# A change to a kernel

A Trainium2 kernel in raw Bass. Each change is traced through the code before it is run; then its result is given, and at the end why.

## The inputs

The reference program's inputs, by name, type and shape:

~~~text
L0_attn_x: float32 [8, 256, 128]
L0_attn_norm_w: float32 [128]
L0_attn_in_proj_w: float32 [772, 128]
L0_attn_conv_w: float32 [256, 4]
L0_attn_conv_b: float32 [256]
L0_attn_A_log: float32 [4]
L0_attn_D: float32 [4]
L0_attn_dt_bias: float32 [4]
L0_attn_out_proj_w: float32 [128, 256]
L0_ffn_norm_gamma: float32 [128]
L0_ffn_slot_norm_gamma: float32 [128]
L0_ffn_slot_embeds: float32 [8, 64, 128]
L0_ffn_w1: float32 [8, 128, 512]
L0_ffn_b1: float32 [8, 512]
L0_ffn_w2: float32 [8, 512, 128]
L0_ffn_b2: float32 [8, 128]
L0_c: float32 [8, 128]
L0_wmod: float32 [128, 768]
~~~

## The kernel

This version passes the check below. Parts that the changes do not touch are left out, as marked.

~~~python
import concourse.bass as bass
from concourse import mybir
from contextlib import ExitStack
def kernel_body(
    nc: bass.Bass,
    x: bass.AP,
    norm_w: bass.AP,
    in_proj_w: bass.AP,
    conv_w: bass.AP,
    conv_b: bass.AP,
    A_log: bass.AP,
    D: bass.AP,
    dt_bias: bass.AP,
    out_proj_w: bass.AP,
    norm_gamma: bass.AP,
    slot_norm_gamma: bass.AP,
    slot_embeds: bass.AP,
    w1: bass.AP,
    b1: bass.AP,
    w2: bass.AP,
    b2: bass.AP,
# ... lines 22 to 24 left out
):
# ... lines 26 to 29 left out
    B, L, DM = x.shape
    H = A_log.shape[0]
    DI = out_proj_w.shape[1]
    HD = DI // H
    TAPS = conv_w.shape[1]
    E, S, _ = slot_embeds.shape
    HID = w1.shape[2]
    P = 128
    CT = DI // P
    NT = L // P
    SL = E * S
    MT = SL // P
    HC = HID // P
    BP = 2
    TP = BP * NT
    W = BP * L
    LN_EPS, RMS_EPS, NORM_FLOOR = 1e-5, 1e-6, 1e-12
    ROWS = in_proj_w.shape[0]
    ROW_BLOCKS = ROWS // P
    Z0, X0, B0, C0 = 0, DI, 2 * DI, 2 * DI + P
    DT0 = 2 * DI + 2 * P
# ... lines 51 to 54 left out
    with ctx:
        def sb(name, shape, dt=fp32):
            return ctx.enter_context(nc.sbuf_tensor(name, shape, dt))
        per_pass = {}
        def sem(name, count=1):
            per_pass[name] = count
            return name, [ctx.enter_context(nc.semaphore(f"{name}_{j}")) for j in range(2)]
# ... lines 62 to 69 left out
        ident = sb("ident", [P, P])
        ident_b = sb("ident_b", [P, P], bf16)
        neg_ident = sb("neg_ident", [P, P], fp16)
        ones_sq = sb("ones_sq", [P, P])
# ... lines 74 to 76 left out
        eo = sb("eo", [P, B, MT, P + 1])
        as_loaded = eo[:, :, :, :].rearrange("p b m d -> p (b m d)")
        w_nat = as_loaded[:, 0:ROW_BLOCKS * P].rearrange("p (n d) -> p n d", n=ROW_BLOCKS)
        wmod_sb = as_loaded[:, ROW_BLOCKS * P:(ROW_BLOCKS + 6) * P]
        se_nat = as_loaded[:, (ROW_BLOCKS + 6) * P:(ROW_BLOCKS + 6 + MT) * P].rearrange("p (n d) -> p n d", n=MT)
        wo_nat = as_loaded[:, (ROW_BLOCKS + 6 + MT) * P:(ROW_BLOCKS + 6 + MT + CT) * P]
        se_sq = as_loaded[:, (ROW_BLOCKS + 6 + MT + CT) * P:(ROW_BLOCKS + 7 + MT + CT) * P]
        spare = as_loaded[:, (ROW_BLOCKS + 7 + MT + CT) * P:(ROW_BLOCKS + 7 + MT + 2 * CT + 2 * BP * CT) * P]
        spare = spare.rearrange("p (n k d) -> p n k d", k=CT, d=P)
        diag_d = spare[:, 0, :, :]
        wo_gated = [spare[:, 1 + BP * j:1 + BP * (j + 1), :, :] for j in range(2)]
        dt_nat = sb("dt_nat", [H, P])
        winT = sb("winT", [P, ROWS])
        woT = sb("woT", [P, CT, P])
        se_ss = sb("se_ss", [P, MT])
        se_r = sb("se_r", [P, MT])
        snT = sb("snT", [P, SL])
        convw = sb("convw", [P, CT, TAPS])
        d_col = sb("d_col", [P, CT])
        blk = sb("blk", [P, 2, H])
        dtb_row = sb("dtb_row", [P, H])
        expA_row = sb("expA_row", [P, H])
        expA_t = sb("expA_t", [P, H])
        RB1, RB2 = 0, E * HC
        RCB = RB2 + E
        RNW = RCB + CT
        RG, RSG = RNW + 1, RNW + 2
        VR = RSG + 1
        vec_nat = sb("vec_nat", [VR, P])
        vecT = sb("vecT", [P, VR])
        c_nat = sb("c_nat", [B, P])
        cT = sb("cT", [P, B])
        cs = sb("cs", [P, B])
        cs_t = sb("cs_t", [P, B])
        g_all = sb("g_all", [P, 1])
        gbT = sb("gbT", [P, B])
        mod_rows = sb("mod_rows", [B, 6, P])
        sgn_T = sb("sgn_T", [P, B])
        sgn_r = sb("sgn_r", [B, P])
        slotsT = sb("slotsT", [P, E, B, S])
        x1tok = sb("x1tok", [P, B * NT, P])
        combT = sb("combT", [P, B, MT, L])
# ... lines 119 to 127 left out
        mods_bc = two("mods_bc", [P, BP, 5, P])
        xntok = two("xntok", [P, TP, P])
        xnT = two("xnT", [P, W])
        zsT = two("zsT", [P, CT, W])
        xcT = two("xcT", [P, CT, W])
        xhT = two("xhT", [P, CT, W])
        BT = two("BT", [P, W])
        CTr = two("CTr", [P, W])
        dv = two("dv", [P, 8, TP * H])
        Q = two("Q", [P, TP, P], bf16)
        ksm = two("ksm", [P, W], bf16)
        rsm = two("rsm", [P, H, W], bf16)
        gm = two("gm", [P, BP, 3, P])
        seg_e = two("seg_e", [P, 3, 512])
        seg_m = two("seg_m", [P, 3, 512])
        xn2tok = two("xn2tok", [P, TP, P + 1])
        rmax = two("rmax", [P, NT])
        cmax = two("cmax", [P, MT])
        rshift = two("rshift", [P, NT], fp16)
        cshift = two("cshift", [P, MT], fp16)
        rcs = two("rcs", [P, MT])
        lt_sb = [t[:, 0:NT, :] for t in seg_e]
        e_disp = [t[:, 0:NT, :] for t in seg_m]
        dtx = [t[:, :, :].rearrange("p k t -> p (k t)").rearrange("p (t c) -> p t c", t=TP) for t in xcT]
# ... lines 152 to 160 stand in the diff
        s_act0 = ctx.enter_context(nc.semaphore("s_act0"))
        s_ready = ctx.enter_context(nc.semaphore("s_ready"))
        s_mod = ctx.enter_context(nc.semaphore("s_mod"))
        s_eo_ones = ctx.enter_context(nc.semaphore("s_eo_ones"))
        x_in = sem("x_in", 16)
        mods_in = sem("mods_in", 16 * BP)
        var_done = sem("var_done")
        root_done = sem("root_done", 2)
        h_done = sem("h_done")
# ... lines 170 to 224 left out
        w2_sb = two("w2_sb", [P, HC, P])
        act_h = [zsT[0], zsT[1]], [xcT[0], xcT[1]]
        eoT = seg_e[0][:, 0:2, :].rearrange("p a (b e s) -> p (a b) e s", e=2, s=S)
        w1_in = sem("w1_in", 16)
        w2_in = sem("w2_in", 16)
        hid_ps = sem("hid_ps", HC)
        gelu_done = sem("gelu_done", HC)
# ... lines 232 to 235 left out
        cb_done = sem("cb_done")
        comb_out_ps = sem("comb_out_ps", NT)
        y_out = sem("y_out")
        y_sent = sem("y_sent", 16)
        rden_done = ctx.enter_context(nc.semaphore("rden_done"))
        rden = two("rden", [P, NT])
        cbuf = xhT
        yout = xin
        mod_dram = nc.dram_tensor("mod_dram", (B, 6 * P), fp32, kind="Internal").ap()
# ... lines 245 to 259 stand in the diff
        def pipeline(eng, visits, once=()):
            todo = sorted([(p + UNIT_AT[j + 2 * it], n, j, it) for n, (p, _) in enumerate(visits)
                           for it in range(PASSES) for j in range(2)]
                          + [(p, n, None, None) for n, (p, _) in enumerate(once)])
            for _, n, j, it in todo:
                if j is None:
                    once[n][1]()
                    continue
                visits[n][1](j, it)
        def of_batch(bi):
# ... lines 270 to 272 left out
        block = ctx.enter_context(nc.Block())
        @block.sync
        def _(sp):
            x_v = x.rearrange("b (n p) d -> p (b n) d", p=P)
            out_v = out.rearrange("b (n p) d -> p (b n) d", p=P)
            def load_x(j, it):
                sp.dma_start(xin[j][:, :, :], x_v[:, bass.ds(it * 2 * TP + j * TP, TP), :]).then_inc(x_in[1][j], 16)
            sp.dma_start(c_nat[:, :], c).then_inc(s_c, 16)
            load_x(0, 0)
            sp.dma_start(w_nat[:, :, :],
# ... lines 283 to 299 stand in the diff
            sp.dma_start(expA_row[:, :],
                         A_log.rearrange("(o h) -> o h", o=1).broadcast_to((P, H))).then_inc(s_small, 16)
# ... lines 302 to 307 stand in the diff
                    sp.dma_start(mods_bc[j][:, bi, m0:5, :].rearrange("p m d -> p (m d)"),
                                 mod_dram[bass.ds(it * 2 * BP + (j * BP + bi), 1), m0 * P:5 * P].broadcast_to((P, (5 - m0) * P))
                                 ).then_inc(mods_in[1][j], 16)
            sp.wait_ge(s_dve0, DVE_GATED)
            sp.dma_start(mod_dram, mod_rows[:, :, :].rearrange("b m d -> b (m d)")).then_inc(s_mod, 16)
            sp.wait_ge(s_mod, 16)
            for j in range(2):
                load_mods(j, 0)
            def next_x(j, it):
                if it == 0:
                    return
                wait_before(sp, basis_done, j, it)
                load_x(j, it)
            def next_mods(j, it):
                if it == 0:
                    return
                wait_before(sp, h2_done, j, it)
                load_mods(j, it)
            def send_parts(j, it):
                wait(sp, ksm_done, j, it)
                if j == 1 and it == 0:
                    sp.wait_ge(s_act0, ACT_RSM)
                wait_before(sp, y_ps, j, it)
                sp.dma_start(rsm[j][0:3, :, :], ksm[j][PART_ROW:PART_ROW + 3 * H, :]).then_inc(rsm_in[1][j], 16)
            pipeline(sp, [(17.06, next_x), (27.7, next_mods), (77.23, send_parts)])
            def load_w(j, it):
                sp.dma_start(w1_sb[j][:, :], w1[bass.ds(it * 2 + j, 1), :, :].rearrange("o d h -> d (o h)")
                             ).then_inc(w1_in[1][j], 16)
                sp.dma_start(w2_sb[j][:, :, :],
# ... lines 337 to 340 left out
            for it in range(E // 2 - 1):
                for j in range(2):
                    wait(sp, hid_ps, j, it)
                    wait(sp, eoT_ps, j, it)
                    load_w(j, it + 1)
            for it in range(B // 2):
                for j in range(2):
                    wait(sp, y_out, j, it)
                    sp.dma_start(out_v[:, bass.ds((it * 2 + j) * NT, NT), :],
                                 yout[j][:, 0:NT, :]).then_inc(y_sent[1][j], 16)
            for j in range(2):
                wait(sp, y_sent, j, B // 2 - 1)
        @block.gpsimd
        def _(pool):
            nc.gpsimd.memset(ones_sq[:, :], 1.0).then_inc(s_pool, 1)
            pool.wait_ge(s_pool, 1)
            nc.gpsimd.affine_select(out=ident[:, :], in_=ones_sq[:, :], compare_op=ALU.is_equal, fill=0.0, base=0,
                                    pattern=[[1, P]], channel_multiplier=-1).then_inc(s_pool, 1)
            nc.gpsimd.affine_select(out=causal[:, :], in_=ones_sq[:, :], compare_op=ALU.is_ge, fill=0.0, base=0,
                                    pattern=[[1, P]], channel_multiplier=-1).then_inc(s_pool, 1)
            nc.gpsimd.memset(neg_half[:, :], -0.5).then_inc(s_pool, 1)
            nc.gpsimd.memset(future[:, :], 0.0).then_inc(s_pool, 1)
            for j in range(2):
                nc.gpsimd.memset(Q[j][:, :, 0:3], -1.0).then_inc(s_pool, 1)
                nc.gpsimd.memset(Q[j][:, :, 3:P], 0.0).then_inc(s_pool, 1)
                nc.gpsimd.memset(xn2tok[j][:, :, P:P + 1], 1.0).then_inc(s_pool, 1)
            pool.wait_ge(s_pool, 11)
            nc.gpsimd.tensor_copy(ident_b[:, :], ident[:, :]).then_inc(s_pool, 1)
            nc.gpsimd.tensor_single_scalar(neg_ident[:, :], ident[:, :], -SHIFT, ALU.mult).then_inc(s_pool, 1)
            nc.gpsimd.affine_select(out=future[:, :], in_=future[:, :], compare_op=ALU.is_ge, fill=-1e30, base=0,
                                    pattern=[[1, P]], channel_multiplier=-1).then_inc(s_pool, 1)
            nc.gpsimd.tensor_tensor(blk[:, 0, :], ident[:, PART_ROW:PART_ROW + H],
                                    ident[:, PART_ROW + H:PART_ROW + 2 * H], ALU.add).then_inc(s_pool, 1)
            pool.wait_ge(s_pool, 15)
            nc.gpsimd.tensor_tensor(blk[:, 1, :], blk[:, 0, :],
                                    ident[:, PART_ROW + 2 * H:PART_ROW + 3 * H], ALU.add).then_inc(s_pool, 1)
            def slot_roots():
                pool.wait_ge(s_act0, ACT_SE)
                nc.gpsimd.tensor_scalar(se_r[:, :], se_ss[:, :], NORM_FLOOR ** 2 / DM, None, ALU.max).then_inc(s_pool, 1)
                pool.wait_ge(s_pool, POOL_ALL + 1)
                nc.gpsimd.tensor_tensor(se_r[:, :], se_r[:, :], neg_half[:, 0:MT], ALU.pow).then_inc(s_pool, 1)
            def inverse_root(kind, done, own, ready, src, k, tiles):
                def visit(j, it):
                    wait(pool, done, j, it, k)
                    nc.gpsimd.tensor_scalar(root[j][:, tiles], src(j)[:, tiles],
                                            (LN_EPS, RMS_EPS, NORM_FLOOR ** 2 / DM)[kind], None,
# ... lines 387 to 396 left out
            def add_basis(j, it):
                wait(pool, h_done, j, it)
                wait(pool, mods_in, j, it)
                for bi in range(BP):
                    t = slice(bi * NT, (bi + 1) * NT)
                    q = nc.gpsimd.tensor_tensor(basis[j][:, t, :], hh[j][:, t, :],
                                                mods_bc[j][:, bi, 2, :].unsqueeze(1).broadcast_to((P, NT, P)), ALU.mult)
# ... lines 404 to 409 left out
            def gate_weights(j, it):
                if it == 0:
                    pool.wait_ge(s_act0, ACT_WO)
                wait_before(pool, o_ps, j, it)
                for bi in range(BP):
                    q = nc.gpsimd.tensor_tensor(wo_gated[j][:, bi, :, :], woT[:, :, :],
                                                mods_bc[j][:, bi, 2, :].unsqueeze(1).broadcast_to((P, CT, P)), ALU.mult)
                q.then_inc(basis_done[1][j], 1)
            var_root1 = inverse_root(0, var_done, pool_own, root_done, variances, 1, slice(0, TP))
# ... lines 419 to 425 stand in the diff
        @block.tensor
        def _(pe):
            def mm(o, lhsT, rhs, start=True, stop=True):
                return nc.tensor.matmul(o, lhsT, rhs, start=start, stop=stop)
            pe.wait_ge(s_pool, POOL_IDENT)
            pe.wait_ge(s_c, 16)
# ... lines 432 to 459 stand in the diff
            def t_slot_embeds():
                pe.wait_ge(s_act0, ACT_SE_UNIT)
                for m in range(MT):
                    q = nc.tensor.transpose(bank[4][:, tile_cols(m)], se_nat[:, m, :], ident[:, :])
                q.then_inc(s_pe0, 1)
            pe.wait_ge(s_pool, POOL_ALL)
            def t_xn(j, it):
                wait(pe, xn_done, j, it)
                wait_before(pe, comb_done, j, it)
                if j == 1 and it == 0:
                    pe.wait_ge(s_act0, ACT_WO)
                for t in range(TP):
                    q = nc.tensor.transpose(bank[4 * j + 3][:, tile_cols(t)], xntok[j][:, t, 0:P], ident[:, :])
                q.then_inc(xnT_ps[1][j], 1)
            def t_xn2(bi):
                def visit(j, it):
                    wait(pe, xn2_done, j, it, bi + 1)
                    for n in range(NT):
                        q = nc.tensor.transpose(bank[4 * j + bi][:, L + n * P:L + (n + 1) * P],
                                                xn2tok[j][:, bi * NT + n, 0:P], ident[:, :])
                    q.then_inc(xn2T_ps[1][j], 1)
                return visit
            def project1(j, it):
                b0, b1, b2, b3 = bank[4 * j:4 * j + 4]
                wait(pe, xnT_done, j, it)
                if it == 0:
                    pe.wait_ge(s_act0, (ACT_WIN, ACT_SN)[j])
                for t in range(TP):
                    q = mm(b3[:, t * H:(t + 1) * H], xnT[j][:, tile_cols(t)], winT[:, DT0:ROWS])
                q.then_inc(proj_ps[1][j], 1)
                wait_before(pe, slots_done, j, it)
                mm(b0[:, :], winT[:, X0:X0 + P], xnT[j][:, :]).then_inc(proj_ps[1][j], 1)
                mm(b1[:, :], winT[:, X0 + P:X0 + 2 * P], xnT[j][:, :]).then_inc(proj_ps[1][j], 1)
                wait_before(pe, slotsT_done, j, it)
                mm(b2[:, :], winT[:, B0:B0 + P], xnT[j][:, :]).then_inc(proj_ps[1][j], 1)
            def project2(j, it):
                wait(pe, nabs_done, j, it)
                mm(bank[4 * j + 3][:, :], winT[:, C0:C0 + P], xnT[j][:, :]).then_inc(proj_ps[1][j], 1)
                wait(pe, xbc_done, j, it, 3)
                mm(bank[4 * j + 2][:, :], winT[:, Z0:Z0 + P], xnT[j][:, :]).then_inc(z_ps[1][j], 1)
            def project3(j, it):
                wait(pe, xbc_done, j, it, 4)
                mm(bank[4 * j + 3][:, :], winT[:, Z0 + P:Z0 + 2 * P], xnT[j][:, :]).then_inc(z_ps[1][j], 1)
            def scores(j, it):
                wait(pe, xbc_done, j, it)
                for bi in range(BP):
# ... lines 506 to 508 left out
                    mm(o[:, 0:L], BT[j][:, t0:t0 + P], CTr[j][:, t0:t0 + L])
                    mm(o[:, L:L + P], BT[j][:, t0 + P:t0 + L], CTr[j][:, t0 + P:t0 + L]).then_inc(g_ps[1][j], 1)
            def running_sums(j, it):
# ... lines 512 to 514 left out
                mm(o[:, 0:TP * H], causal[:, :], dv[j][:, WD, :], stop=False)
                w4 = dv[j][:, WD, :].rearrange("p (b n h) -> p b n h", b=BP, n=NT)
                o4 = o[:, 0:TP * H].rearrange("p (b n h) -> p b n h", b=BP, n=NT)
                mm(o4[:, :, 1, :], ones_sq[:, :], w4[:, :, 0, :], start=False).then_inc(cum_ps[1][j], 1)
            def part_rows(j, it):
                wait(pe, parts_done, j, it)
                o = bank[4 * j + 2][:, :].bitcast(bf16)
                for t in range(TP):
                    q = nc.tensor.transpose(o[:, tile_cols(t)], Q[j][:, t, :], ident_b[:, :])
                q.then_inc(parts_ps[1][j], 1)
            def t_xh(j, it):
                for bi in range(BP):
                    wait(pe, g_done, j, it, bi + 1)
                    wait(pe, silu_done, j, it, 4)
                    for n in range(NT):
                        for k in range(CT):
                            t = bi * NT + n
                            q = nc.tensor.transpose(bank[4 * j + bi][:, tile_cols(n * CT + k)],
                                                    xhT[j][:, k, tile_cols(t)], ident[:, :])
                    q.then_inc(xht_ps[1][j], 1)
            def segment(f):
                def visit(j, it):
# ... lines 537 to 545 left out
                    if g < 2:
                        mm(o[:, :], ksm[j][:, bi * L:bi * L + P],
                           rsm[j][:, 2 * g:2 * g + 2, bi * L:(bi + 1) * L], stop=False)
                        mm(o[:, :].rearrange("p (h t) -> p h t", h=2)[:, :, 0:P], ident_b[:, :],
                           future[:, :].unsqueeze(1).broadcast_to((P, 2, P)), start=False).then_inc(seg_ps[1][j], 1)
                    else:
                        mm(o[:, :], ksm[j][:, bi * L + P:bi * L + L],
                           rsm[j][:, :, bi * L + P:(bi + 1) * L], stop=False)
                        mm(o[:, :].rearrange("p (h t) -> p h t", h=H), ident_b[:, :],
                           future[:, :].unsqueeze(1).broadcast_to((P, H, P)), start=False).then_inc(seg_ps[1][j], 1)
                return visit
            def y_of(bi):
                def visit(j, it):
                    wait(pe, dtx_done, j, it, bi + 1)
                    for k in range(CT):
                        mm(bank[4 * j + bi][:, k * L:(k + 1) * L], diag_d[:, k, :], xhT[j][:, k, bi * L:(bi + 1) * L],
# ... lines 562 to 564 left out
                        for h in (2 * k, 2 * k + 1):
                            o = bank[4 * j + bi][(h % 2) * HD:(h % 2 + 1) * HD, k * L:(k + 1) * L]
                            mm(o, dtx[j][:, bi * NT, h * HD:(h + 1) * HD],
                               seg_m[j][:, k, (h % 2) * L:(h % 2 + 1) * L], start=False, stop=False)
                            q = mm(o[:, P:L], dtx[j][:, bi * NT + 1, h * HD:(h + 1) * HD],
# ... lines 570 to 572 left out
            def project_out(bi):
                def visit(j, it):
                    wait(pe, yg_done, j, it, bi + 1)
                    wait(pe, basis_done, j, it)
                    for n in range(NT):
                        t = bi * NT + n
                        for k in range(CT):
                            q = mm(bank[4 * j + bi][:, tile_cols(n)], xhT[j][:, k, tile_cols(t)], wo_gated[j][:, bi, k, :],
                                   start=k == 0, stop=k == CT - 1)
# ... lines 582 to 587 left out
            def logits(bi):
                def visit(j, it):
# ... lines 590 to 594 left out
                    for n in range(NT):
                        mm(by_token(j, bi, n)[:, :], xn2T[j][:, tile_cols(bi * NT + n)],
                           snT[:, :]).then_inc(lt_ps[1][j], 1)
                return visit
            def t_logits(bi):
                def visit(j, it):
# ... lines 601 to 605 left out
                    for m in range(MT):
                        o = by_slot(j, bi, m // 2)
                        for n in range(NT):
                            at = (m % 2) * L + n * P
                            q = nc.tensor.matmul(o[:, at:at + P], lt_sb[j][:, n, tile_cols(m)], ident[:, :],
                                                 is_transpose=True, start=at == 0, stop=at == 512 - P,
                                                 skip_group_check=True)
# ... lines 613 to 615 left out
            def shifts(bi):
                def visit(j, it):
                    wait(pe, rshift_done, j, it, bi + 1)
                    wait(pe, cshift_done, j, it, bi + 1)
                    for n in range(NT):
                        for m in range(MT):
                            q = nc.tensor.matmul(by_token(j, bi, n)[:, tile_cols(m)],
                                                 cshift[j][:, m:m + 1].broadcast_to((P, P)), neg_ident[:, :],
                                                 start=False, stop=True, skip_group_check=True)
                        q.then_inc(shift_ps[1][j], 1)
                    for m2 in range(2):
                        for n in range(NT):
                            q = nc.tensor.matmul(by_slot(j, bi, m2)[:, :].rearrange("p (m t) -> p m t", m=2)[:, :, tile_cols(n)],
                                                 rshift[j][:, n:n + 1].broadcast_to((P, P)),
                                                 neg_ident[:, :].unsqueeze(1).broadcast_to((P, 2, P)),
                                                 start=False, stop=True, skip_group_check=True)
                        q.then_inc(shift_ps[1][j], 1)
                return visit
            def fill_slots(bi):
                def visit(j, it):
                    wait(pe, disp_done, j, it, 2 * bi + 2)
                    for m in range(MT):
                        o = by_token(j, bi, m // 2)[:, (m % 2) * (P + 1):(m % 2 + 1) * (P + 1)]
                        for n in range(NT):
                            q = mm(o, e_disp[j][:, n, tile_cols(m)], xn2tok[j][:, bi * NT + n, :],
# ... lines 641 to 644 left out
            def t_slots(bi):
                def visit(j, it):
                    wait(pe, slots_done, j, it, bi + 1)
                    wait(pe, comb_done, j, it, 2 * bi + 2)
                    for m in range(MT):
                        q = nc.tensor.transpose(bank[4 * j + 2][:, tile_cols(m)], slots[j][:, m, :], ident[:, :])
                    q.then_inc(slotsT_ps[1][j], 1)
                return visit
            visits = [(-11.85, t_xn), (-8.25, project1), (-5.29, project2), (4.92, project3), (7.52, scores),
                      (7.54, running_sums), (17.64, part_rows), (17.66, t_xh), (25.92, segment(0)),
                      (25.94, segment(1)), (29.71, segment(2)), (30.48, segment(3)), (33.47, y_of(0)),
                      (34.7, segment(4)), (36.12, segment(5)), (36.97, project_out(0)), (40.29, y_of(1)),
                      (42.61, project_out(1)), (47.75, t_xn2(0)), (50.67, logits(0)), (50.69, t_xn2(1)),
# ... lines 658 to 664 stand in the diff
                for j in range(2):
                    wait(pe, w1_in, j, it)
                    for k in range(HC):
                        if j == 0:
                            wait_before(pe, gelu_done, 1, it)
                        else:
                            wait(pe, gelu_done, 0, it, k + 1)
                        mm(bank[k][:, :], w1_sb[j][:, tile_cols(k)],
                           slotsT[:, bass.ds(it * 2 + j, 1), :, :].rearrange("p e b s -> p (e b s)")
                           ).then_inc(hid_ps[1][j], 1)
            def outputs(it):
                for j in range(2):
# ... lines 677 to 679 left out
                    for k in range(HC):
                        q = mm(bank[4 + j][:, :], w2_sb[j][:, k, :], act_h[j][k // 2][:, k % 2, :],
                               start=k == 0, stop=k == HC - 1)
                    q.then_inc(eoT_ps[1][j], 1)
            def t_outputs(it):
# ... lines 685 to 688 left out
                for b in range(B):
                    q = nc.tensor.transpose(bank[6 + b // 4][:, tile_cols(b % 4)],
                                            eoT[:, b, :, :].rearrange("p e s -> p (e s)"), ident[:, :])
# ... lines 692 to 695 left out
            for it in range(E // 2 - 1):
# ... lines 697 to 699 left out
            t_outputs(E // 2 - 1)
            pe.wait_ge(eo_done, E)
            pe.wait_ge(s_eo_ones, 1)
            for it in range(B // 2):
                for j in range(2):
                    wait(pe, cb_done, j, it)
                    wait_before(pe, y_out, j, it)
                    for n in range(NT):
                        for m in range(MT):
                            q = mm(bank[2 * j + n][:, 0:P + 1], cbuf[j][:, m // 2, (m % 2) * L + n * P:(m % 2) * L + n * P + P],
                                   eo[:, bass.ds(it * 2 + j, 1), m, :].rearrange("p b d -> p (b d)"),
                                   start=m == 0, stop=m == MT - 1)
                        q.then_inc(comb_out_ps[1][j], 1)
        @block.scalar
        def _(act):
            A = nc.scalar.activation
            act.dma_start(wmod_sb[:, 0:2 * P], wmod[:, 0:2 * P]).then_inc(s_wmod, 16)
# ... lines 717 to 733 stand in the diff
                w = vecT[:, RNW:RNW + 1]
                A(winT[:, 0:512], bank[1][:, :], ACT.Identity, scale=w).then_inc(s_act0, 1)
                A(winT[:, 512:ROWS], bank[2][:, 0:ROWS - 512], ACT.Identity, scale=w).then_inc(s_act0, 1)
            def unit_slots():
                act.wait_ge(s_pool, POOL_SE)
                for m in range(MT):
                    q = A(se_nat[:, m, :], se_nat[:, m, :], ACT.Identity, scale=se_r[:, m:m + 1])
                q.then_inc(s_act0, 1)
            def copy_wo():
                act.wait_ge(s_pe0, PE_WO)
                A(woT[:, :, :], bank[7][:, 0:CT * P].rearrange("p (k d) -> p k d", k=CT), ACT.Copy).then_inc(s_act0, 1)
            def copy_sn():
                act.wait_ge(s_dve0, DVE_G)
                act.wait_ge(s_pe0, PE_SE)
                A(snT[:, :], bank[4][:, :], ACT.Identity, scale=g_all[:, :]).then_inc(s_act0, 1)
            def small_rows():
                act.wait_ge(s_small, N_SMALL)
                A(expA_t[:, :], expA_row[:, :], ACT.Exp)
                for k in range(CT):
                    A(diag_d[:, k, :], ident[:, :], ACT.Identity, scale=d_col[:, k:k + 1])
            def mods(j, it, bi):
                return bass.ds(it * 2 * BP + j * BP + bi, 1)
            def squares(j, unused, tiles):
                for t in tiles:
                    q = A(unused[:, t, 0:P], hh[j][:, t, :], ACT.Square, scale=float(DM) ** -0.5,
                          accum_out=ms[j][:, t:t + 1])
# ... lines 760 to 768 left out
            def copy_xnT(j, it):
                wait(act, xnT_ps, j, it)
                A(xnT[j][:, :], bank[4 * j + 3][:, :], ACT.Copy).then_inc(xnT_done[1][j], 1)
            def copy_xn2T(bi):
                def visit(j, it):
                    wait(act, xn2T_ps, j, it, bi + 1)
                    A(xn2T[j][:, bi * L:(bi + 1) * L], bank[4 * j + bi][:, L:2 * L], ACT.Copy
                      ).then_inc(xn2T_done[1][j], 1)
                return visit
            def first_tap(j, it):
                for k in range(CT):
                    wait(act, proj_ps, j, it, k + 2)
                    A(xcT[j][:, k, :], bank[4 * j + k][:, :], ACT.Identity, bias=vecT[:, RCB + k:RCB + k + 1],
                      scale=convw[:, k, TAPS - 1:TAPS]).then_inc(xbc_done[1][j], 1)
                wait(act, proj_ps, j, it, 4)
                A(BT[j][:, :], bank[4 * j + 2][:, :], ACT.Copy).then_inc(xbc_done[1][j], 1)
            def exp_dt(j, it):
                wait(act, nabs_done, j, it)
                A(dv[j][:, EDT, :], dv[j][:, NABS, :], ACT.Exp).then_inc(edt_done[1][j], 1)
            def copy_c(j, it):
                wait(act, proj_ps, j, it, 5)
                A(CTr[j][:, :], bank[4 * j + 3][:, :], ACT.Copy).then_inc(xbc_done[1][j], 1)
            def silu_z(k):
                def visit(j, it):
                    wait(act, z_ps, j, it, k + 1)
                    A(zsT[j][:, k, :], bank[4 * j + 2 + k][:, :], ACT.Silu).then_inc(silu_done[1][j], 1)
                return visit
            def silu_x(k):
                def visit(j, it):
                    wait(act, conv_done, j, it, k + 1)
                    A(xhT[j][:, k, :], xcT[j][:, k, :], ACT.Silu).then_inc(silu_done[1][j], 1)
                return visit
            def copy_scores(j, it):
                for bi in range(BP):
                    wait(act, g_ps, j, it, bi + 1)
                    A(gm[j][:, bi, :, :].rearrange("p n t -> p (n t)"), bank[4 * j + bi][:, 0:3 * P], ACT.Copy
                      ).then_inc(g_done[1][j], 1)
            def copy_parts(j, it):
                wait(act, parts_ps, j, it)
                A(ksm[j][:, :], bank[4 * j + 2][:, :].bitcast(bf16)[:, 0:W], ACT.Copy).then_inc(ksm_done[1][j], 1)
            def decay(f):
                def visit(j, it):
# ... lines 811 to 813 left out
                    A(seg_e[j][:, f % 3, :], bank[4 * j + 2 + f % 2][:, :], ACT.Exp).then_inc(seg_done[1][j], 1)
                return visit
            def copy_logits(bi):
                def visit(j, it):
                    for n in range(NT):
                        wait(act, lt_ps, j, it, 2 * bi + n + 1)
                        A(lt_sb[j][:, n, :], bank[4 * j + (2, 0)[bi] + n][:, :], ACT.Copy).then_inc(lt_done[1][j], 1)
                return visit
            def exps(bi):
                def visit(j, it):
                    for n in range(NT):
                        wait(act, shift_ps, j, it, 4 * bi + n + 1)
                        A(e_disp[j][:, n, :], bank[4 * j + (2, 0)[bi] + n][:, :], ACT.Exp).then_inc(disp_done[1][j], 1)
                    for m2 in range(2):
                        wait(act, shift_ps, j, it, 4 * bi + NT + m2 + 1)
                        A(combT[:, mods(j, it, bi), 2 * m2:2 * m2 + 2, :].rearrange("p b m t -> p (b m t)"),
                          bank[4 * j + (0, 2)[bi] + m2][:, :], ACT.Exp).then_inc(comb_done[1][j], 1)
                return visit
            def copy_slotsT(bi):
                def visit(j, it):
                    wait(act, slotsT_ps, j, it, bi + 1)
                    A(slotsT[:, :, mods(j, it, bi), :].rearrange("p e b s -> p e (b s)"),
                      bank[4 * j + 2][:, :].rearrange("p (e s) -> p e s", e=E),
                      ACT.Identity, scale=vecT[:, RG:RG + 1]).then_inc(slotsT_done[1][j], 1)
                return visit
            visits = [(-22.63, mean_squares1), (-5.87, copy_xnT), (-2.21, exp_dt), (-2, first_tap),
                      (-1.06, copy_c), (3.2, silu_z(0)), (3.3, silu_z(1)), (3.4, silu_x(0)), (3.5, silu_x(1)), (8.26, copy_scores),
                      (8.28, copy_parts), (32.39, decay(0)), (32.41, decay(1)), (34, decay(2)),
                      (37.07, decay(3)), (40.7, decay(4)), (40.72, decay(5)), (44.99, mean_squares2(0)),
# ... lines 843 to 849 stand in the diff
                  combT[:, bass.ds(it * 2 + j, 1), :, :].rearrange("p b m t -> p (b m t)"), ACT.Copy
                  ).then_inc(cb_done[1][j], 1)
            def gelus(it):
                for j in range(2):
                    for k in range(HC):
                        wait(act, hid_ps, j, it, k + 1)
                        wait_before(act, eoT_ps, j, it)
                        A(act_h[j][k // 2][:, k % 2, :], bank[k][:, :], ACT.Gelu,
                          bias=vecT[:, bass.ds(it * 2 * HC + (RB1 + j * HC + k), 1)]).then_inc(gelu_done[1][j], 1)
            def copy_eo(it):
                for g in range(2):
                    act.wait_ge(eo_ps, it * 2 + (g + 1))
                    A(eo[:, 4 * g:4 * g + 4, bass.ds(it, 1), 0:P].rearrange("p b m d -> p b (m d)"),
# ... lines 863 to 866 left out
            for it in range(E // 2 - 1):
                gelus(it + 1)
                copy_eo(it)
            copy_eo(E // 2 - 1)
            for it in range(B // 2 - 1):
# ... lines 872 to 875 left out
        def _(dve):
# ... lines 877 to 882 left out
            dve.wait_ge(s_pe0, PE_C)
            step0(V.tensor_copy(cT[:, :], bank[0][:, P:P + B]))
            assert n0[0] == DVE_C
            dve.wait_ge(s_act0, ACT_TANH)
            step0(V.scalar_tensor_tensor(cs[:, :], cs_t[:, :], 1.0, cT[:, :], ALU.add, ALU.mult))
            step0(V.tensor_scalar(cs[:, :], cs[:, :], 0.5, None, ALU.mult))
# ... lines 889 to 918 left out
            def vectors():
                dve.wait_ge(s_pe0, PE_VEC)
                step0(V.tensor_copy(vecT[:, :], bank[0][:, 0:VR]))
                assert n0[0] == DVE_VEC
                step0(V.tensor_tensor(g_all[:, :], vecT[:, RG:RG + 1], vecT[:, RSG:RSG + 1], ALU.mult))
# ... lines 924 to 930 left out
            def rows_of_mods():
                dve.wait_ge(s_pe0, PE_ROWS)
                for g, o in ((0, bank[7]), (1, bank[4])):
                    q = V.tensor_copy(mod_rows[:, 3 * g:3 * g + 3, :], o[0:B, 0:3 * P].rearrange("b (m d) -> b m d", m=3))
                step0(q)
                step0(V.tensor_copy(gbT[:, :], bank[7][:, 3 * P:3 * P + B]))
# ... lines 937 to 939 left out
            def gate_columns():
                gate_of(gbT[:, :], sgn_T[:, :])
                dve.wait_ge(s_small, N_SMALL)
                dve.wait_ge(s_pool, POOL_ALL)
# ... lines 944 to 959 left out
            def centre1(j, it):
                if it:
                    wait(dve, mods_in, j, it)
                else:
                    dve.wait_ge(s_pe0, PE_MOD[j])
                wait(dve, var_done, j, it)
                centre(j, it, 0, range(BP), own_norm1)
            def modulate1(j, it):
                wait(dve, root_done, j, it, 1)
                modulation(j, it, 0, range(BP)).then_inc(h_done[1][j], 1)
# ... lines 970 to 986 left out
            def dt_in(j, it):
                wait(dve, proj_ps, j, it, 1)
                d = dv[j]
                step(j, it, V.tensor_tensor(d[:, VV, :].rearrange("p (t h) -> p t h", h=H),
                                            bank[4 * j + 3][:, 0:TP * H].rearrange("p (t h) -> p t h", h=H),
                                            dtb_row[:, :].unsqueeze(1).broadcast_to((P, TP, H)), ALU.add))
                V.scalar_tensor_tensor(d[:, NABS, :], d[:, VV, :], -1.0, d[:, VV, :], ALU.mult, ALU.min
                                       ).then_inc(nabs_done[1][j], 1)
            def softplus_steps(j, it):
# ... lines 996 to 1007 left out
                V.scalar_tensor_tensor(d[:, WD, :].rearrange("p (t h) -> p t h", h=H),
                                       d[:, DTH, :].rearrange("p (t h) -> p t h", h=H), 1.0,
                                       expA_t[:, :].unsqueeze(1).broadcast_to((P, TP, H)), ALU.mult, ALU.mult
                                       ).then_inc(w_done[1][j], 1)
            def conv_steps(j, it):
                for k in range(CT):
                    wait(dve, xbc_done, j, it, k + 1)
                    acc = xcT[j][:, k, :].rearrange("p (b t) -> p b t", b=BP)
                    src = bank[4 * j + k][:, :].rearrange("p (b t) -> p b t", b=BP)
                    for back in range(1, TAPS):
                        q = V.scalar_tensor_tensor(acc[:, :, back:L], src[:, :, 0:L - back],
# ... lines 1019 to 1043 left out
            def parts(j, it):
                wait(dve, cum_ps, j, it)
                cum = bank[4 * j + 2][:, 0:TP * H].rearrange("p (t h) -> p t h", h=H)
                r = dv[j][:, PP, :].rearrange("p (t h) -> p t h", h=H)
                def part(i):
                    return Q[j][:, :, PART_ROW + i * H:PART_ROW + (i + 1) * H]
# ... lines 1050 to 1054 left out
            def dt_times_x(j, it):
                for bi in range(BP):
                    wait(dve, xht_ps, j, it, bi + 1)
                    V.tensor_tensor(
                        dtx[j][:, bi * NT:(bi + 1) * NT, :].rearrange("p t (h d) -> p (t h) d", h=H),
                        bank[4 * j + bi][:, :].rearrange("p (g d) -> p g d", d=HD),
                        dv[j][:, DTH, bi * NT * H:(bi + 1) * NT * H].unsqueeze(2).broadcast_to((P, NT * H, HD)),
                        ALU.mult).then_inc(dtx_done[1][j], 1)
            def weigh(f):
                def visit(j, it):
# ... lines 1065 to 1070 left out
                    else:
                        n, s = H, gm[j][:, bi, 2, :]
                    w = 512 // n
                    V.tensor_tensor(seg_m[j][:, g, :].rearrange("p (h t) -> p h t", h=n),
                                    seg_e[j][:, g, :].rearrange("p (h t) -> p h t", h=n),
                                    s.unsqueeze(1).broadcast_to((P, n, w)), ALU.mult).then_inc(m_done[1][j], 1)
                return visit
            def gate(bi):
                def visit(j, it):
                    wait(dve, y_ps, j, it, bi + 1)
                    v = (slice(None), slice(None), slice(bi * L, (bi + 1) * L))
                    V.tensor_tensor(xhT[j][v], bank[4 * j + bi][:, :].rearrange("p (k t) -> p k t", k=CT), zsT[j][v],
# ... lines 1083 to 1109 left out
            def norm_slots(bi):
                def visit(j, it):
# ... lines 1112 to 1116 left out
                    for m2 in range(2):
                        q = V.tensor_tensor(slots[j][:, 2 * m2:2 * m2 + 2, :], ps[m2][:, :, 0:P],
                                            rcs[j][:, 2 * m2:2 * m2 + 2].unsqueeze(2).broadcast_to((P, 2, P)), ALU.mult)
                    q.then_inc(slots_done[1][j], 1)
                return visit
            visits = [(-37.62, statistics1), (-35.75, centre1), (-34.13, modulate1), (-6.46, unit1),
                      (-1.93, dt_in), (0.56, conv_and_softplus), (21.7, parts),
                      (29.03, dt_times_x), (29.94, weigh(0)), (30.3, weigh(1)),
                      (32.61, weigh(2)), (36.36, gate(0)), (36.65, weigh(3)), (38.62, weigh(4)),
                      (38.64, weigh(5)), (38.86, x1(0)), (38.94, statistics2(0)), (42.02, modulate2(0)),
                      (42.71, gate(1)), (43.77, x1(1)), (43.79, statistics2(1)), (47.33, modulate2(1)),
# ... lines 1128 to 1134 stand in the diff
                    if it:
                        dve.wait_ge(eo_ps, it * 2)
                    V.scalar_tensor_tensor(eoT[:, :, j, :], bank[4 + j][:, :].rearrange("p (b s) -> p b s", b=B),
                                           vecT[:, bass.ds(it * 2 + (RB2 + j), 1)],
                                           gbT[:, :].unsqueeze(2).broadcast_to((P, B, S)), ALU.add, ALU.mult
                                           ).then_inc(eoT_done[1][j], 1)
            for it in range(B // 2):
                for j in range(2):
                    wait_before(dve, y_sent, j, it)
                    for n in range(NT):
# ... lines 1145 to 1173 left out
~~~

## The check

Each version is built for the chip and then run in the instruction-level simulator with its race detector on. The run must end, and the outputs must be finite and agree with the reference within bounds. A version can fail by a data race, a semaphore race, a deadlock, NaN or inf, wrong values, a read of memory that it has not written, or a refusal by the build. The simulator fills memory that was never written with NaN and refuses most reads of bytes that still belong to an earlier tile.

## Change 1, to the kernel above

~~~diff
--- before.py
+++ after.py
@@ -152,9 +152,9 @@
         xn2T = CTr
         slots = [t[:, :].rearrange("p (m d) -> p m d", m=MT) for t in BT]
         bank = [ctx.enter_context(nc.psum_tensor(f"bank{i}", [P, 512], fp32)) for i in range(8)]
-        s_c, s_vec, s_wmod, s_wmod_b, s_w, s_wo, s_se, s_small = [
+        s_c, s_vec, s_wmod, s_wmod_b, s_w, s_dt, s_wo, s_se, s_small = [
             ctx.enter_context(nc.semaphore(n))
-            for n in ("s_c", "s_vec", "s_wmod", "s_wmod_b", "s_w", "s_wo", "s_se", "s_small")]
+            for n in ("s_c", "s_vec", "s_wmod", "s_wmod_b", "s_w", "s_dt", "s_wo", "s_se", "s_small")]
         s_pool = ctx.enter_context(nc.semaphore("s_pool"))
         s_pe0 = ctx.enter_context(nc.semaphore("s_pe0"))
         s_dve0 = ctx.enter_context(nc.semaphore("s_dve0"))
@@ -245,15 +245,15 @@
         PASSES = B // (2 * BP)
         UNIT_AT = [0.0, 4.04, 91.03, 95.07]
         VV, NABS, EDT, U, U2, PP, DTH, WD = range(8)
-        N_VEC, N_WO, N_SMALL = 16 * 6, 16 * 2, 16 * (3 + H)
-        POOL_IDENT, POOL_ALL = 2, 16
+        N_VEC, N_SMALL = 16 * 6, 16 * (3 + H)
+        POOL_IDENT, POOL_IDENT_B, POOL_ALL = 2, 12, 16
         POOL_SE = POOL_ALL + 2
-        PE_C, PE_MOD, PE_VEC, PE_W, PE_ROWS, PE_WO, PE_SE = 1, (2, 3), 4, 5, 6, 7, 8
+        PE_C, PE_MOD, PE_VEC, PE_W, PE_ROWS, PE_WO, PE_SE = 1, (2, 5), 3, 4, 6, 7, 8
         DVE_C, DVE_CS, DVE_VEC, DVE_G, DVE_ROWS, DVE_GATED = 1, 3, 4, 5, 7, 11
         ACT_TANH = 1
-        ACT_SE = ACT_TANH + MT
-        ACT_WIN = ACT_SE + 2
-        ACT_SE_UNIT = ACT_WIN + 1
+        ACT_WIN = ACT_TANH + 2
+        ACT_SE = ACT_WIN + MT
+        ACT_SE_UNIT = ACT_SE + 1
         ACT_WO = ACT_SE_UNIT + 1
         ACT_SN = ACT_WO + 1
         ACT_RSM = ACT_SN + 1
@@ -283,17 +283,6 @@
                          in_proj_w[0:ROW_BLOCKS * P, :].rearrange("(n p) d -> p n d", p=P)).then_inc(s_w, 16)
             load_x(1, 0)
             sp.dma_start(wmod_sb[:, 2 * P:6 * P], wmod[:, 2 * P:6 * P]).then_inc(s_wmod_b, 16)
-            vecs = [
-                (RB1, E * HC, b1.rearrange("e (c p) -> (e c) p", p=P)),
-                (RB2, E, b2),
-                (RCB, CT, conv_b.rearrange("(c p) -> c p", p=P)),
-                (RNW, 1, norm_w.rearrange("(o p) -> o p", o=1)),
-                (RG, 1, norm_gamma.rearrange("(o p) -> o p", o=1)),
-                (RSG, 1, slot_norm_gamma.rearrange("(o p) -> o p", o=1)),
-            ]
-            for r0, n, src in vecs:
-                sp.dma_start(vec_nat[r0:r0 + n, :], src).then_inc(s_vec, 16)
-            sp.dma_start(dt_nat[:, :], in_proj_w[DT0:ROWS, :]).then_inc(s_wo, 16)
             sp.dma_start(convw[:, :, :], conv_w.rearrange("(c p) k -> p c k", p=P)).then_inc(s_small, 16)
             sp.dma_start(dtb_row[:, :],
                          dt_bias.rearrange("(o h) -> o h", o=1).broadcast_to((P, H))).then_inc(s_small, 16)
@@ -302,6 +291,9 @@
             for h in range(H):
                 sp.dma_start(d_col[(h % 2) * HD:(h % 2 + 1) * HD, h // 2:h // 2 + 1],
                              D[h:h + 1].rearrange("(o h) -> o h", o=1).broadcast_to((HD, 1))).then_inc(s_small, 16)
+            sp.dma_start(se_nat[:, :, :],
+                         slot_embeds.rearrange("(n a) s d -> (a s) n d", a=P // S)).then_inc(s_se, 16)
+            sp.dma_start(wo_nat[:, :], out_proj_w).then_inc(s_wo, 16)
             def load_mods(j, it):
                 m0 = 2 if it == 0 else 0
                 for bi in range(BP):
@@ -419,7 +411,7 @@
             ms_root1 = inverse_root(1, ms_done, pool_own, root_done, mean_squares, 1, slice(0, TP))
             visits = [(-23.59, var_root1), (-14.84, ms_root1), (-0.21, add_basis), (3.06, gate_weights),
                       (15.9, var_root(0)), (55.17, var_root(1)), (56.18, ms_root(0)), (56.2, ms_root(1))]
-            pipeline(pool, visits, once=[(-18.0, slot_roots)])
+            pipeline(pool, visits, once=[(-12.0, slot_roots)])
             for j in range(2):
                 wait(pool, slotsT_done, j, PASSES - 1)
             nc.gpsimd.memset(eo[:, :, :, P:P + 1], 1.0).then_inc(s_eo_ones, 1)
@@ -432,28 +424,34 @@
             nc.tensor.transpose(bank[0][:, P:P + B], c_nat[:, :], ident[0:B, 0:B]).then_inc(s_pe0, 1)
             pe.wait_ge(s_wmod, 16)
             pe.wait_ge(s_dve0, DVE_CS)
-            one_row = ident[:, 0:1].broadcast_to((P, P))
-            for j in range(2):
+            pe.wait_ge(s_pool, POOL_IDENT_B)
+            one = ident_b[:, 0:1]
+            def first_mods(j):
+                o = bank[5 + j][:, :].rearrange("p (b m d) -> p b m d", b=BP, m=2)
                 for bi in range(BP):
-                    b, o = j * BP + bi, bank[5 + j][:, 2 * bi * P:2 * (bi + 1) * P]
-                    mm(o, cs[:, b:b + 1].broadcast_to((P, P)), wmod_sb[:, 0:2 * P], stop=False)
-                    q = mm(o[:, P:2 * P], ones_sq[:, :], one_row, start=False)
-                q.then_inc(s_pe0, 1)
+                    b = j * BP + bi
+                    nc.tensor.matmul(o[:, bi, :, :].rearrange("p m d -> p (m d)"), cs[:, b:b + 1].broadcast_to((P, P)),
+                                     wmod_sb[:, 0:2 * P], start=bi == 0, stop=False, skip_group_check=True)
+                nc.tensor.matmul(o[:, :, 1, :], one.broadcast_to((P, P)), one.unsqueeze(1).broadcast_to((P, BP, P)),
+                                 start=False, stop=True, skip_group_check=True).then_inc(s_pe0, 1)
+            first_mods(0)
             pe.wait_ge(s_vec, N_VEC)
             nc.tensor.transpose(bank[0][:, 0:VR], vec_nat[:, :], ident[0:VR, 0:VR]).then_inc(s_pe0, 1)
             pe.wait_ge(s_w, 16)
             for n in range(ROW_BLOCKS):
                 q = nc.tensor.transpose(bank[1 + n // 4][:, tile_cols(n % 4)], w_nat[:, n, :], ident[:, :])
-            pe.wait_ge(s_wo, N_WO)
+            pe.wait_ge(s_dt, 16)
             nc.tensor.transpose(bank[2][:, 2 * P:2 * P + H], dt_nat[:, :], ident[0:H, 0:H]).then_inc(s_pe0, 1)
+            first_mods(1)
             pe.wait_ge(s_wmod_b, 16)
             mm(bank[7][0:B, 0:3 * P], cs[:, :], wmod_sb[:, 0:3 * P], stop=False)
-            mm(bank[7][0:B, P:2 * P], ones_sq[:, 0:B], one_row, start=False)
+            mm(bank[7][0:B, P:2 * P], one.broadcast_to((P, B)), one.broadcast_to((P, P)), start=False)
             mm(bank[4][0:B, 0:3 * P], cs[:, :], wmod_sb[:, 3 * P:6 * P], stop=False)
-            mm(bank[4][0:B, P:2 * P], ones_sq[:, 0:B], one_row, start=False)
+            mm(bank[4][0:B, P:2 * P], one.broadcast_to((P, B)), one.broadcast_to((P, P)), start=False)
             mm(bank[7][:, 3 * P:3 * P + B], wmod_sb[:, tile_cols(5)], cs[:, :]).then_inc(s_pe0, 1)
             def t_wo():
                 pe.wait_ge(s_dve0, DVE_ROWS)
+                pe.wait_ge(s_wo, 16)
                 for k in range(CT):
                     q = nc.tensor.transpose(bank[7][:, tile_cols(k)], wo_nat[:, tile_cols(k)], ident[:, :])
                 q.then_inc(s_pe0, 1)
@@ -658,7 +656,7 @@
                       (51.88, t_logits(0)), (55.23, shifts(0)), (59.07, fill_slots(0)), (60.99, logits(1)),
                       (63.88, t_slots(0)), (67.8, t_logits(1)), (74.22, shifts(1)), (77.74, fill_slots(1)),
                       (80.63, t_slots(1))]
-            pipeline(pe, visits, once=[(-8.4, t_wo), (-8.1, t_slot_embeds)])
+            pipeline(pe, visits, once=[(-8.0, t_wo), (-4.3, t_slot_embeds)])
             for j in range(2):
                 wait(pe, slotsT_done, j, PASSES - 1)
             def hidden(it):
@@ -717,17 +715,27 @@
             nc.scalar.preload_act_table(ACT.Exp)
             act.wait_ge(s_dve0, DVE_C)
             A(cs_t[:, :], cT[:, :], ACT.Tanh, scale=0.5).then_inc(s_act0, 1)
-            act.dma_start(se_nat[:, :, :],
-                          slot_embeds.rearrange("(n a) s d -> (a s) n d", a=P // S)).then_inc(s_se, 16)
-            act.dma_start(wo_nat[:, :], out_proj_w).then_inc(s_wo, 16)
+            act.dma_start(dt_nat[:, :], in_proj_w[DT0:ROWS, :]).then_inc(s_dt, 16)
+            vecs = [
+                (RB1, E * HC, b1.rearrange("e (c p) -> (e c) p", p=P)),
+                (RB2, E, b2),
+                (RCB, CT, conv_b.rearrange("(c p) -> c p", p=P)),
+                (RNW, 1, norm_w.rearrange("(o p) -> o p", o=1)),
+                (RG, 1, norm_gamma.rearrange("(o p) -> o p", o=1)),
+                (RSG, 1, slot_norm_gamma.rearrange("(o p) -> o p", o=1)),
+            ]
+            for r0, n, src in vecs:
+                act.dma_start(vec_nat[r0:r0 + n, :], src).then_inc(s_vec, 16)
             def rsm_rows(j):
                 act.wait_ge(s_pool, POOL_ALL)
                 return A(rsm[j][:, :, :], blk[:, 1, :].unsqueeze(2).broadcast_to((P, H, W)), ACT.Copy)
             rsm_rows(0)
-            act.wait_ge(s_se, 16)
-            for m in range(MT):
-                A(se_sq[:, :], se_nat[:, m, :], ACT.Square, scale=float(DM) ** -0.5, accum_out=se_ss[:, m:m + 1]).then_inc(s_act0, 1)
-                act.wait_ge(s_act0, ACT_TANH + m + 1)
+            def slot_squares():
+                act.wait_ge(s_se, 16)
+                for m in range(MT):
+                    A(se_sq[:, :], se_nat[:, m, :], ACT.Square, scale=float(DM) ** -0.5,
+                      accum_out=se_ss[:, m:m + 1]).then_inc(s_act0, 1)
+                    act.wait_ge(s_act0, ACT_SE - MT + m + 1)
             def scale_win():
                 act.wait_ge(s_dve0, DVE_VEC)
                 act.wait_ge(s_pe0, PE_W)
@@ -843,7 +851,7 @@
                       (49.71, mean_squares2(1)), (51.03, copy_xn2T(0)), (51.05, copy_logits(0)),
                       (52.83, copy_xn2T(1)), (58.82, exps(0)), (68.98, copy_logits(1)),
                       (72.32, copy_slotsT(0)), (78.39, exps(1)), (88.36, copy_slotsT(1))]
-            pipeline(act, visits, once=[(-20.0, scale_win), (-19.0, unit_slots), (-7.0, small_rows), (-5.0, copy_wo),
+            pipeline(act, visits, once=[(-20.0, scale_win), (-19.5, slot_squares), (-7.2, unit_slots), (-7.0, small_rows), (-5.0, copy_wo),
                                         (-4.5, copy_sn), (-1.5, lambda: rsm_rows(1).then_inc(s_act0, 1))])
             def copy_comb(j, it):
                 A(cbuf[j][:, :, :].rearrange("p a b -> p (a b)"),
@@ -1128,7 +1136,7 @@
                       (47.35, unit2(0)), (49.67, unit2(1)), (52.11, token_max(0)), (52.13, slot_max(0)),
                       (60.62, norm_slots(0)), (76.21, token_max(1)), (76.23, slot_max(1)),
                       (86.44, norm_slots(1))]
-            pipeline(dve, visits, once=[(-33.0, vectors), (-6.0, rows_of_mods), (-2.1, gate_columns)])
+            pipeline(dve, visits, once=[(-31.6, vectors), (-6.0, rows_of_mods), (-2.1, gate_columns)])
             for it in range(E // 2):
                 for j in range(2):
                     wait(dve, eoT_ps, j, it)
~~~

### Trace

1. The hunks in order.
 - Semaphores: `s_dt` is added.
 - Constants: `N_WO` goes and `POOL_IDENT_B`=12 is new. `PE_MOD` becomes (2, 5), `PE_VEC` 3, `PE_W` 4. `ACT_WIN` now precedes `ACT_SE`.
 - sync: the `vec_nat` and `dt_nat` loads leave; the `se_nat` and `wo_nat` loads arrive.
 - gpsimd: `slot_roots` moves from -18.0 to -12.0.
 - tensor prologue: `first_mods` on banks 5 and 6, bf16 `one` operands, waits on `s_dt` and `s_wo`.
 - tensor `once`: `t_wo` goes to -8.0, `t_slot_embeds` to -4.3.
 - scalar prologue: `dt_nat` and vector loads; `slot_squares` becomes a function.
 - scalar `once`: `slot_squares` at -19.5, `unit_slots` at -7.2.
 - vector `once`: `vectors` at -31.6.

2. `s_dt`: `act.dma_start(dt_nat...).then_inc(s_dt, 16)` is matched by `pe.wait_ge(s_dt, 16)` before the `dt_nat` transpose. `s_wo` now has one increment of 16 and `t_wo` waits 16 before reading `wo_nat`. `s_vec` still has six loads against `N_VEC` = 96. Each waits for a full total, as the Trainium skill's DMA page asks. Closed.

3. `s_pe0` by hand: `c_nat` transpose 1, `first_mods(0)` 2, `vec_nat` transpose 3, `dt_nat` transpose 4, `first_mods(1)` 5, the last bank 7 matmul 6, `t_wo` 7, `t_slot_embeds` 8. These equal `PE_C`, `PE_MOD[0]`, `PE_VEC`, `PE_W`, `PE_MOD[1]`, `PE_ROWS`, `PE_WO`, `PE_SE`.

4. `s_act0`, with MT = 4 (`snT` fills one 512-column bank): tanh 1, `scale_win` 2 and 3 = `ACT_WIN`, `slot_squares` 4 to 7 = `ACT_SE`, `unit_slots` 8, `copy_wo` 9, `copy_sn` 10, `rsm_rows(1)` 11. The inner wait `ACT_SE - MT + m + 1` is 4 for m=0 and 7 for m=3. The values agree.

5. `s_pool`: `ones_sq` 1, `ident` 2, `causal` 3, `neg_half` 4, `future` 5, three memsets per j to 11, `ident_b` 12. So `POOL_IDENT_B` = 12 is the copy that writes `ident_b`, and nothing Pool does before it needs PE.

6. `first_mods` values: does `one` give 1 everywhere? `ident_b[:, 0:1]` is 1 on partition 0 and 0 elsewhere, so the product over k is 1·1 = 1 at every output. The bi=0 matmul has `start=True`, which clears the whole bank's bits. The bi=1 matmul writes columns 256 to 511 with bits clear, so it overwrites. The `one` matmul then adds at columns 128–255 and 384–511, where bits are set. The PSUM page describes this idiom of one clearing matmul with disjoint columns. Both operands of the adding matmul are bf16. Closed.

7. Vector order: j=1 adds `UNIT_AT[1]` = 4.04. `statistics1` -37.62, `centre1` -35.75, `modulate1` -34.13, `statistics1` j1 -33.58, `centre1` j1 -31.71, `vectors` -31.6. `centre1` j1 waits for `s_pe0` 5, which needs only loads and `DVE_CS`; PE does not wait for `vectors` in that stretch. No cycle.

8. Pool and scalar order: Pool runs `ms_root1` j0 (-14.84), `slot_roots` (-12.0), `ms_root1` j1 (-10.8). Scalar runs `mean_squares1` j0 (-22.63), `scale_win`, `slot_squares`, `mean_squares1` j1 (-18.59), `unit_slots` (-7.2). `slot_roots` needs `ACT_SE`, which lies ahead of any scalar wait on it; `unit_slots` needs 18 on `s_pool`, which `slot_roots` gives. No cycle.

9. Tensor order, j=0 with `UNIT_AT[0]` = 0.0: `t_xn` j0 -11.85, `project1` j0 -8.25, `t_wo` -8.0, `t_xn` j1 -7.81, `project2` j0 -5.29, `t_slot_embeds` -4.3, `project1` j1 -4.21. Before the change `t_slot_embeds` stood at -8.1, ahead of `project2` j0.
 `project1` j0 before `t_wo`: it needs `ACT_WIN` = 3. `scale_win` waits `DVE_VEC`, so banks 0, 1 and 2 have been read by then. Fine. `t_xn` j1 needs `ACT_WO`, from `copy_wo`, which waits `PE_WO` = 7; `t_wo` is ahead of it. Fine.

10. Does anything in `project2` j0 need work that follows `t_slot_embeds`? Its lines are `wait(pe, nabs_done, j, it)`, a matmul into bank 3, then `wait(pe, xbc_done, j, it, 3)`. The increments of `xbc_done` are on the scalar engine: two in `first_tap`'s loop, the third by the `BT` copy, the fourth in `copy_c`. So the wait for 3 needs `first_tap` j0 to finish.
 Scalar order around it: `copy_xnT` j0 -5.87, `copy_wo` -5.0, `copy_sn` -4.5, `exp_dt` j0 -2.21, `first_tap` j0 -2. `copy_sn` is issued first and holds `act.wait_ge(s_pe0, PE_SE)`, that is 8.

11. At this point `s_pe0` is 7, left by `t_wo`. The eighth increment is `q.then_inc(s_pe0, 1)` in `t_slot_embeds`, which comes after `project2` j0 in PE's own stream. So PE stands at `xbc_done` >= 3, waiting for `first_tap` j0. The scalar engine stands at `copy_sn`, waiting for `t_slot_embeds`. Each engine has its own instruction stream and neither can skip a wait. Could `copy_c` supply the third count? It stands at -1.06, also behind `copy_sn`. The cycle has no exit. If the earlier `nabs_done` wait also failed to pass, PE would stop in the same place.
 The key order is fixed by `sorted` on `p + UNIT_AT[...]`: -5.29 < -4.3 on PE, and -4.5 < -2 on the scalar engine. It does not vary with timing.

12. Remaining places. Bank 4: the `rows_of_mods` read is covered by `t_wo`'s wait for `DVE_ROWS`, ahead of `t_slot_embeds` on PE. `se_nat`: `slot_squares` waits `s_se`, and `unit_slots` overwrites only after `POOL_SE`, which follows `ACT_SE`. The definitions of `wait` and `gate_of` are left out; neither alters the cycle of steps 10 and 11.

13. Weighing: counts, operands and bank reuse up to `t_xn` j1 all close, so no data race or wrong value is found earlier. The one fault is moving `t_slot_embeds` to -4.3, behind `project2` j0, while `copy_sn` stays ahead of `first_tap` j0. It is certain on every schedule. The forecast is that PE and the scalar engine wait on each other for ever in the first pass.

Verdict before the run: it deadlocks (chance of passing: 3 in 100).

### Result

The version deadlocked.

~~~text
DeadlockException: Deadlock detected!
simulate(): machine quiescent with 53 timeline(s) still parked — deadlock:
  core 0 I-1428: parked on SemWait { wait: SyncWait { sync_type: semaphore, id: 110, ant_name: Some("s_pe0"), wait_mode: sem_ge_imm, wait_value: Some(8), wait_reg: None }, receive_overhead_ns: 8 }
  core 0 I-1973: parked on SemWait { wait: SyncWait { sync_type: semaphore, id: 146, ant_name: Some("xbc_done_0"), wait_mode: sem_ge_imm, wait_value: Some(1), wait_reg: None }, receive_overhead_ns: 7 }
[cut]
~~~

## Trying a fix

Steps 10 and 11 found this cycle. I-1428, `s_pe0` at 8, is `copy_sn`'s wait for `PE_SE`; I-1973, `xbc_done_0` at 1, is the vector engine's first `conv_steps` wait, starved by `first_tap`. PE's cut-off wait must be released by putting `t_slot_embeds` before `project2`.

~~~diff
--- before.py
+++ after.py
@@ -657,5 +657,5 @@
                       (63.88, t_slots(0)), (67.8, t_logits(1)), (74.22, shifts(1)), (77.74, fill_slots(1)),
                       (80.63, t_slots(1))]
-            pipeline(pe, visits, once=[(-8.0, t_wo), (-4.3, t_slot_embeds)])
+            pipeline(pe, visits, once=[(-8.0, t_wo), (-5.5, t_slot_embeds)])
             for j in range(2):
                 wait(pe, slotsT_done, j, PASSES - 1)
~~~

At -5.5 `t_slot_embeds` follows `t_wo` and `t_xn` j1 and precedes `project2` j0 at -5.29. It waits for `unit_slots`, which stands on the scalar engine before `copy_xnT` j0, so `project1` j0 has already required it. `PE_WO` stays 7 and `PE_SE` 8, and `t_wo` covers the earlier read of bank 4. `copy_sn` can then finish and reach `first_tap`. The remaining risk is a race or value fault that the deadlock hid, likely small. Chance of passing: 88 in 100.

The patched version passed the check.

The run confirms that `t_slot_embeds` at -5.5 removes the deadlock and that nothing it hid fails the check; the patched version was not run on a chip. The patch cures the fault. It gives up only the place behind `project2` j0 that the change chose. Another place is `copy_sn` at -1.9, behind `first_tap` j0 and ahead of `copy_xnT` j1 at -1.83; no run tested it. By the code that order also breaks the cycle, so "must be released by" in the try is too strong.

## Why change 1 failed

The deciding rule, that a wait must not precede in its own stream the work its release depends on, follows from the code: `sorted` fixes each stream's order. Before the change `t_slot_embeds` stood at -8.1, ahead of `project2`, and that protected the same `copy_sn` and `first_tap` positions.

A chip would hang too (not run): the Trainium skill states that each engine has its own instruction stream and meets the others only through semaphores.

The trace in hindsight. The forecast was right. Steps 10 and 11 decided it, and the patched version bears them out.

Step 1 lists under the tensor prologue "waits on `s_dt` and `s_wo`"; the `s_wo` wait is inside `t_wo`, run from the pipeline.

Step 7 says "which needs only loads and `DVE_CS`"; `s_pe0` 5 also needs `s_pool` at `POOL_IDENT_B`, 12. No cycle follows from that.

The open doubt in step 11 about `nabs_done` is likely settled. The Vector wait in `conv_steps` is likely reached from `conv_and_softplus` (0.56), after `dt_in` (-1.93), so `nabs_done` had been issued. Step 12 names the left-out definition of `wait`; the results agree with its use.

To carry over. When a step is moved in a position-sorted pipeline, list each engine's new order and check that no engine waits, ahead of the step that signals, for work that is held, directly or through further engines, behind the wait for that signal.
